# A change to a kernel

A Trainium2 kernel in raw Bass. Each change is traced through the code before it is run; then its result is given, and at the end why.

## The inputs

From the reference program:

~~~python
kernel_name = 'mk_xattn_ffn_d1_seqx_r2_94b504'
~~~

The reference program's inputs, by name, type and shape:

~~~text
x: float32 [32, 256, 512]
ctx_1024: float32 [32, 256, 512]
mask_BxS2_bf1: bool [32, 256]
mask_BxSxS2_bk0: bool [32, 256, 256]
L0_xattn_Wq: float32 [512, 512]
L0_xattn_Wk: float32 [512, 512]
L0_xattn_Wv: float32 [512, 512]
L0_xattn_Wo: float32 [512, 512]
L0_ffn_tile_sigs: float32 [8, 32]
L0_ffn_W: float32 [8, 512, 512]
L0_ffn_b: float32 [8, 512]
~~~

## The kernel

This version passes the check below. Parts that the changes do not touch are left out, as marked.

~~~python
from contextlib import ExitStack
import numpy as np
import concourse.bass as bass
from concourse import mybir
F32 = mybir.dt.float32
F32R = mybir.dt.float32r
I32 = mybir.dt.int32
U32 = mybir.dt.uint32
U8 = mybir.dt.uint8
U16 = mybir.dt.uint16
BF16 = mybir.dt.bfloat16
ALU = mybir.AluOpType
ACT = mybir.ActivationFunctionType
AX = mybir.AxisListType
P = 128
B, S, DM = 32, 256, 512
H, DH = 16, 32
KC = DM // P
# ... lines 19 to 26 left out
NE, DP = 8, 32
PB = P // B
NR = (S + NE * (PB - 1)) // PB
# ... lines 30 to 35 left out
def wait_alone(eng, sem, value, passed):
    wait(eng, sem, value)
    if not isinstance(value, int):
        eng.sem_inc(passed, 1)
def wait(eng, sem, value):
    if isinstance(value, int) and value <= 0:
        return
    eng.wait_ge(sem, value)
# ... lines 44 to 66 left out
        self.groups = B // nb
# ... lines 68 to 82 left out
class Short:
    def __init__(self):
        self.nb, self.c = 2, 4
# ... lines 86 to 92 stand in the diff
            return stack.enter_context(nc.sbuf_tensor(name, shape, dt))
        def sem(name):
            return top.enter_context(nc.semaphore(name))
        pS = top.enter_context(nc.psum_tensor("pS", [P, 2, 2 * 512], F32))
        pT = top.enter_context(nc.psum_tensor("pT", [P, 2, 512], F32))
        pA = top.enter_context(nc.psum_tensor("pA", [P, 2, 512], F32))
        ident = sb("ident", [P, P])
        neg_half = sb("neg_half", [P, 1])
        gather_rows = sb("gather_rows", [P, NR], I32)
        scatter_rows = sb("scatter_rows", [P, NR], I32)
# ... lines 103 to 113 stand in the diff
        w_hi["o"] = sb("wo_hi", [P, KC, DM], F32R, attn_stack)
        w_lo["o"] = sb("wo_lo", [P, KC, DM], F32R, attn_stack)
        FULL = f = Form(1, NBLKS)
        st = ExitStack()
# ... lines 118 to 124 left out
        f.x_sb = sb("x_f", [P, f.c, DM], F32, st)
# ... lines 126 to 129 left out
        f.bias = sb("bias_f", [P, f.c, f.nbk, BK], F32, st)
# ... lines 131 to 134 left out
        f.vd = sb("vd_f", [P, f.slots, H // 2, 2 * DH], F32, st)
        f.s_sb = sb("s_f", [P, f.nbk, H * BK], F32, st)
        f.row = sb("row_f", [P, 2, 4, H], F32, st)
        f.pt = sb("pt_f", [P, f.nbk, H // 2, P], F32, st)
# ... lines 139 to 145 stand in the diff
        SHORT = h = Short()
        st = ExitStack()
# ... lines 148 to 156 left out
        h.bias = sb("bias", [P, 2 * h.c, BK], F32, st)
# ... lines 158 to 165 left out
        h.x_sb = sb("x", [P, 2 * h.c, DM], F32, st)
# ... lines 167 to 170 left out
        h.row = sb("row", [P, h.c, 4, H], F32, st)
# ... lines 172 to 181 left out
        r1 = sb("r1", [P, 3, 2], F32, prep)
# ... lines 183 to 192 left out
        h.s_sb = sb("s", [P, h.c, H * BK], F32, st)
# ... lines 194 to 200 stand in the diff
        c_before, c_expert, c_first, c_upto, c_batch, c_pos = columns(choose, CHOOSE)
        c_slot, c_block = columns(slots, SLOTS)
        attn_stack.close()
# ... lines 204 to 210 stand in the diff
        def part_of(t, n):
            return wf_hl[:, t, n * KC * DM:(n + 1) * KC * DM]
        def load_expert(sp, t):
            sp.dma_start(part_of(t, 1).bitcast(F32).rearrange("p (c n) -> p c n", c=KC),
# ... lines 215 to 223 stand in the diff
        mask_loaded = sem("mask_loaded")
# ... lines 225 to 232 left out
        wo_loaded = sem("wo_loaded")
# ... lines 234 to 236 left out
        w_lo_ready = {n: sem(f"w{n}_lo_ready") for n in "qkvo"}
        bias_loaded = sem("bias_loaded")
        pool_passed, dve_passed, sync_passed = sem("pool_passed"), sem("dve_passed"), sem("sync_passed")
# ... lines 240 to 242 left out
        rv = sem("route_vector")
        rp = sem("route_product")
        FOUND = 3 + 5
        MATCHED = FOUND + 10
# ... lines 247 to 274 left out
        y_stat_ready = sem("y_stat_ready")
# ... lines 276 to 281 stand in the diff
        xt_lo_ready = sem("xt_lo_ready")
# ... lines 283 to 318 left out
        all_a_drained = [sem(f"all_a_drained_{b}") for b in range(2)]
# ... lines 320 to 328 stand in the diff
                row = sp.snap(g * (c * P) + q * P) if not isinstance(g, int) else g * c * P + q * P
                if not (isinstance(g, int) and g == 0):
                    b, count = f.output_read(g - 1, q)
                    wait(sp, all_a_drained[b], count)
                sp.dma_start(f.x_sb[:, q, :], x[bass.ds(row, P), :]).then_inc(all_x_loaded[q], 16)
# ... lines 334 to 343 left out
            def load_mask(g):
                b0 = first_batch(g)
                wait_alone(sp, all_bias_ready, g * c, sync_passed)
                for n in range(f.nbk):
                    sp.dma_start(f.mask_u8[:, :, n, :],
                                 mask[f.first_block + n, :, bass.ds(b0, f.nb)].rearrange("p b q k -> p (b q) k"))\
                        .then_inc(all_mask_in, 16)
# ... lines 351 to 358 stand in the diff
                for q in range(c):
                    load_x(i, q)
# ... lines 361 to 367 stand in the diff
            sp.wait_ge(all_q_done, f.groups * KC)
            sp.wait_ge(all_v_done, f.groups * f.nt)
# ... lines 370 to 376 stand in the diff
                wait(pool, all_ctx_hi_ready, g + 1)
                pool.tensor_tensor(f.ctx_lo[:].rearrange("p c s k -> p s c k"), f.ctx_raw[:],
                                   f.ctx_hi[:].bitcast(F32).rearrange("p c s k -> p s c k"), ALU.subtract)\
                    .then_inc(all_ctx_lo_ready, 1)
            def rstd(g, q):
                n = g * c + q
                wait_alone(pool, all_mom_ready, n + 1, pool_passed)
                pool.tensor_scalar(f.rstd[:, q, 0:1], f.mom[:, q, 1:2], EPS, None, ALU.add).then_inc(all_var_ready, 1)
                pool.wait_ge(all_var_ready, n + 1)
                pool.tensor_tensor(f.rstd[:, q, 1:2], f.rstd[:, q, 0:1], neg_half[:], ALU.pow).then_inc(all_rstd_ready, 1)
                wait_alone(pool, all_rstd_ready, n + 1, pool_passed)
                pool.tensor_scalar(f.rstd[:, q, 2:3], f.mom[:, q, 0:1], f.rstd[:, q, 1:2], -1.0,
# ... lines 389 to 400 stand in the diff
                wait(pool, all_s_drained, g * (c * f.nbk))
                wait_alone(pool, all_pad_ready, g + 1, pool_passed)
                for q in range(c):
                    pool.tensor_scalar(f.bias[:, q].rearrange("p n k -> p (n k)"),
                                       f.mask_u8[:, q].rearrange("p n k -> p (n k)"),
                                       f.pad_big[:, q:q + 1], -BIG, ALU.mult, ALU.add).then_inc(all_bias_ready, 1)
# ... lines 407 to 418 left out
        def full_scalar(act, f):
# ... lines 420 to 465 left out
            def normalise(g, q):
                n = g * c + q
                wait(act, all_shift_ready, n + 1)
                wait(act, all_xt_done, n + 1 - c)
                act.activation(f.xn[:, q, :], f.x_sb[:, q, :], ACT.Identity, bias=f.rstd[:, q, 2:3],
                               scale=f.rstd[:, q, 1:2]).then_inc(all_xn_ready, 1)
# ... lines 472 to 490 left out
                    ot_high(i, q)
# ... lines 492 to 498 stand in the diff
            dve.memset(f.kd[:], 0.0).then_inc(all_zeroed, 1)
            dve.memset(f.vd[:], 0.0).then_inc(all_zeroed, 1)
            def moments(g, q):
                n = g * c + q
                dve.wait_ge(all_x_loaded[q], 16 * g + 16)
                dve.bn_stats(f.stat[:, q, :], f.x_sb[:, q, :]).then_inc(all_stat_ready, 1)
# ... lines 505 to 507 left out
            def xt_low(g, q):
                dve.wait_ge(all_xt_hi_ready, g * c + q + 1)
                t = slice(q * P, (q + 1) * P)
                dve.tensor_tensor(f.xt_lo[:, :, t], pT[:, q % 2, :].rearrange("p (c n) -> p c n", c=KC),
                                  f.xt_hi[:, :, t].bitcast(F32), ALU.subtract).then_inc(all_t_drained[q % 2], 2)
            def mask_scores(i, q):
# ... lines 514 to 516 left out
                for k in range(f.nbk):
                    u = n * f.nbk + k
                    dve.wait_ge(all_s_done, u + 1)
                    ring = (q * f.nbk + k) % 2
# ... lines 521 to 532 left out
            def row_sums(i, q):
# ... lines 534 to 540 left out
                dve.reciprocal(f.row[:, q % 2, 3, :], f.row[:, q % 2, 2, :]).then_inc(all_inv_ready, 1)
            def o_scale(i, q):
# ... lines 543 to 547 left out
                dve.tensor_tensor(f.o_sb[:].rearrange("p (h e) -> p h e", h=H),
                                  pA[:, b, :].rearrange("p (h e) -> p h e", h=H),
                                  f.row[:, q % 2, 3, :].unsqueeze(2).broadcast_to([P, H, DH]), ALU.mult)\
                    .then_inc(all_a_drained[b], 1)
            def ot_low(i, q):
                dve.wait_ge(ot_hi_ready, i * c + q + 1)
                dve.tensor_tensor(f.ot_lo[:].rearrange("p c n -> p (c n)"), pT[:, q % 2, :],
                                  f.ot_hi[:].rearrange("p c n -> p (c n)").bitcast(F32), ALU.subtract)\
                    .then_inc(all_t_drained[q % 2], 2)
# ... lines 557 to 569 stand in the diff
            def group(i):
# ... lines 571 to 587 left out
        def full_tensor(pe, f):
# ... lines 589 to 643 left out
            def scores(i, q):
                for n in range(f.nbk):
                    u = (i * c + q) * f.nbk + n
                    ring = (q * f.nbk + n) % 2
                    wait(pe, all_s_drained, u - 1)
                    for m in range(KC):
# ... lines 650 to 653 left out
                        for g2 in range(2):
                            half = slice(g2 * 64, (g2 + 1) * 64)
# ... lines 656 to 712 left out
        def short_sync(sp, h):
# ... lines 714 to 720 left out
            def load_x(t):
                r = t % (2 * h.c)
                wait(sp, added, t + 1 - 2 * h.c)
                sp.dma_start(h.x_sb[:, r, :], x[t * P:(t + 1) * P, :]).then_inc(x_loaded[r], 16)
            def load_mask(g):
                b0 = h.nb * g
                wait(sp, bias_ready, h.c * g)
                sp.dma_start(h.mask_u8[:], mask[NBLKS - 1, :, b0:b0 + h.nb].rearrange("p b q k -> p (b q) k"))\
# ... lines 729 to 736 stand in the diff
            for c in range(KC):
# ... lines 738 to 752 left out
            load_x(2)
# ... lines 754 to 762 stand in the diff
                    g, q = divmod(t, h.c)
                    if q == 0 and g + 2 < h.groups:
# ... lines 765 to 772 left out
                    if t == h.tiles - 5:
                        sp.wait_ge(kt_done, h.groups)
                        sp.wait_ge(q_done, KC * h.groups)
                        sp.wait_ge(v_done, h.groups)
                        load_expert_set(sp, FIRST_FREE)
                    if t == h.tiles - 2:
                        sp.wait_ge(s_done, h.tiles)
                        sp.wait_ge(s_drained, h.tiles)
                        load_expert_set(sp, LATER_FREE)
                store_y(h.tiles - 2)
                sp.wait_ge(op_done, h.tiles)
# ... lines 784 to 790 stand in the diff
                pool.wait_ge(ctx_hi_ready, g + 1)
                pool.tensor_tensor(h.ctx_lo[:, g % 2].rearrange("p c s k -> p s c k"), h.ctx_raw[:],
                                   h.ctx_hi[:, g % 2].bitcast(F32).rearrange("p c s k -> p s c k"), ALU.subtract)\
# ... lines 794 to 799 left out
            def rstd(t):
# ... lines 801 to 803 left out
                pool.tensor_scalar(r[:, 0:1], h.mom[:, t % h.c, 1:2], EPS, None, ALU.add).then_inc(var_ready, 1)
                pool.wait_ge(var_ready, t + 1)
                pool.tensor_tensor(r[:, 1:2], r[:, 0:1], neg_half[:], ALU.pow).then_inc(rstd_ready, 1)
# ... lines 807 to 818 stand in the diff
                wait(pool, s_drained, h.c * (g - 1))
                pool.wait_ge(pad_ready, g + 1)
                for q in range(h.c):
                    pool.tensor_scalar(h.bias[:, (h.c * g + q) % (2 * h.c), :], h.mask_u8[:, q, :],
                                       h.pad_big[:, q:q + 1], -BIG, ALU.mult, ALU.add).then_inc(bias_ready, 1)
# ... lines 824 to 829 left out
            pool.memset(neg_half[:], -0.5).then_inc(half_set, 1)
# ... lines 831 to 835 left out
            mask_bias(0)
# ... lines 837 to 842 stand in the diff
                .then_inc(w_lo_ready["o"], 1)
            xt_low(1)
            normalise_p(0)
            def tiles():
                for t in range(h.tiles):
# ... lines 848 to 856 left out
                    if q == 1 and g + 2 < h.groups:
# ... lines 858 to 863 stand in the diff
                        ins.then_inc(wf_lo_pool, 1)
# ... lines 865 to 871 stand in the diff
                return pS[:, 1, b * 512:(b + 1) * 512]
            def ctx_high(g):
                act.wait_ge(ctx_loaded, 16 * h.nb * (g + 1))
                wait(act, v_done, g - 1)
                act.copy(h.ctx_hi[:, g % 2].rearrange("p c s k -> p s c k"), h.ctx_raw[:]).then_inc(ctx_hi_ready, 1)
            def xt_high(g):
                act.wait_ge(xt_loaded, 16 * (g + 1))
                wait(act, q_done, KC * g)
                for k in range(KC):
                    act.copy(h.xt_hi[:, k, :], h.xt_raw[:, k, :]).then_inc(xt_hi_ready, 1)
            def k_copy(g):
                act.wait_ge(k_done, g + 1)
                act.copy(h.k_sb[:], bank(0)).then_inc(q_drained[0], 1)
# ... lines 885 to 902 left out
            def q_copy(g, m):
                act.wait_ge(q_done, KC * g + m + 1)
                act.copy(h.qt[:, g % 2, m, :], bank(m % 2)).then_inc(q_drained[m % 2], 1)
            def exps(t):
# ... lines 907 to 909 left out
                act.activation(p, p, ACT.Exp, scale=h.rstd[:, t % h.c, 2:3]).then_inc(exp_ready, 1)
            def pt_copy(t):
                for b in range(2):
                    act.wait_ge(pt_done, 2 * t + b + 1)
                    act.copy(h.pt[:, 4 * b:4 * b + 4, :].rearrange("p r n -> p (r n)"), pT[:, b, :]).then_inc(p_copied, 1)
            def ot_high(t):
# ... lines 916 to 921 stand in the diff
            act.dma_start(sig[:], sigs_t).then_inc(chosen_loaded, 16)
            act.dma_start(pe_sb[:], pe_t).then_inc(chosen_loaded, 16)
            act.dma_start(choose[:], choose_d).then_inc(chosen_loaded, 16)
            act.dma_start(ident[:], ident_d).then_inc(ident_loaded, 16)
# ... lines 926 to 936 left out
            act.copy(w_hi["v"][:].rearrange("p c n -> p (c n)"), wv_raw[:]).then_inc(w_hi_ready["v"], 1)
# ... lines 938 to 949 left out
            def tiles():
                for t in range(h.tiles):
# ... lines 952 to 973 left out
                    if q == 2 and g + 2 < h.groups:
                        k_copy(g + 2)
# ... lines 976 to 984 stand in the diff
            def moments(t):
                r = t % (2 * h.c)
                dve.wait_ge(x_loaded[r], 16 * (t // (2 * h.c) + 1))
                dve.bn_stats(h.stat[:, t % 2, :], h.x_sb[:, r, :]).then_inc(stat_ready, 1)
# ... lines 989 to 991 left out
            def mask_scores(t):
# ... lines 993 to 1004 left out
                dve.scalar_tensor_tensor(p, h.row[:, t % h.c, 0, :].unsqueeze(2).broadcast_to([P, H, BK]), FLOOR, p,
                                         ALU.max, ALU.subtract).then_inc(shifted, 1)
            def row_sums(t):
                row = h.row[:, t % h.c]
                dve.wait_ge(exp_ready, t + 1)
                dve.tensor_reduce(row[:, 1, :], h.s_sb[:, t % h.c, :].rearrange("p (h k) -> p h k", h=H),
                                  AX.X, ALU.add).then_inc(sum_ready, 1)
                dve.wait_ge(sum_ready, t + 1)
                dve.tensor_scalar(row[:, 2, :], row[:, 1, :], TINY, None, ALU.max).then_inc(floored, 1)
                dve.wait_ge(floored, t + 1)
                dve.reciprocal(row[:, 3, :], row[:, 2, :]).then_inc(inv_ready, 1)
            def ot_low(t):
                dve.wait_ge(ot_hi_ready, t + 1)
                dve.tensor_tensor(h.ot_lo[:].rearrange("p c n -> p (c n)"), pA[:, 0, :],
                                  h.ot_hi[:].rearrange("p c n -> p (c n)").bitcast(F32), ALU.subtract)\
# ... lines 1020 to 1031 stand in the diff
            step = [0]
            def done(ins):
                step[0] += 1
                ins.then_inc(rv, 1)
                dve.wait_ge(rv, step[0])
            def low(n, raw):
                dve.wait_ge(w_hi_ready[n], 1)
                dve.tensor_tensor(w_lo[n][:].rearrange("p c n -> p (c n)"), raw[:],
                                  w_hi[n][:].rearrange("p c n -> p (c n)").bitcast(F32), ALU.subtract)\
                    .then_inc(w_lo_ready[n], 1)
            def low_part(n, raw, c):
                dve.wait_ge(w_hi_ready[n], c + 1)
                dve.tensor_tensor(w_lo[n][:, c, :], raw[:, c * DM:(c + 1) * DM], w_hi[n][:, c, :].bitcast(F32), ALU.subtract)\
                    .then_inc(w_lo_ready[n], 1)
# ... lines 1046 to 1086 left out
            done(dve.tensor_tensor(match[:, :, 1, :], match[:, :, 0, :], halves_wide(c_pos, PB * NR), ALU.mult))
            dve.wait_ge(mask_loaded, 16)
            dve.tensor_reduce(early[:], mask_early[:].rearrange("p k n -> p (k n)").bitcast(U32), AX.X, ALU.max)\
# ... lines 1090 to 1095 stand in the diff
            done(dve.tensor_copy(expert_of[:], started[:]))
            low("v", wv_raw)
            dve.wait_ge(early_sum, 1)
            dve.tensor_scalar(short_flag[:], pA[0:1, 1, 300:301], 0.0, None, ALU.is_equal).then_inc(flag_ready, 1)
# ... lines 1100 to 1127 left out
        def short_tensor(pe, h):
# ... lines 1129 to 1137 left out
            def project_k(g):
                pe.wait_ge(ctx_lo_ready, g + 1)
                dst = free_bank(0, 3 * g)
# ... lines 1141 to 1145 left out
            def transpose_k(g):
                dst = free_bank(1, 4 * g)
# ... lines 1148 to 1153 left out
            def project_q(g, m):
                if g > 0:
                    pe.wait_ge(xt_lo_ready, KC * (g + 1))
                dst = free_bank(m % 2, (3 * g + 1, 4 * g + 1, 3 * g + 2, 4 * g + 2)[m])
# ... lines 1158 to 1164 left out
            def project_v(g):
                dst = free_bank(1, 4 * g + 3)
# ... lines 1167 to 1171 left out
            def scores(t):
# ... lines 1173 to 1177 left out
                for m in range(KC):
                    for g2 in range(2):
                        half = slice(g2 * 64, (g2 + 1) * 64)
# ... lines 1181 to 1246 left out
            def tiles():
                for t in range(h.tiles):
# ... lines 1249 to 1264 left out
                    if q == 3 and g + 2 < h.groups:
                        transpose_k(g + 2)
                        project_q(g + 2, 0)
# ... lines 1268 to 1381 stand in the diff
                for c in range(KC):
                    for m, (a, part) in enumerate(((hi, 0), (hi, 1), (lo, 0))):
                        o = (part * KC + c) * DM
                        w = wf_hl[:, bass.ds(e, 1), o:o + DM].rearrange("p a n -> p (a n)")
                        mm = pe.matmul(pA[:, r % 2, :], a[:, c * P:(c + 1) * P], w,
# ... lines 1387 to 1408 stand in the diff
                for r in range(3):
                    eng.wait_ge(x_loaded[r], 16)
                eng.wait_ge(ident_loaded, 16)
                eng.wait_ge(zeroed, 4)
                eng.wait_ge(bias_ready, SHORT.c)
                eng.wait_ge(mom_ready, 3)
                eng.wait_ge(scale_ready, 2)
                eng.wait_ge(ctx_lo_ready, 2)
                eng.wait_ge(xt_lo_ready, 2 * KC)
                eng.wait_ge(w_lo_ready["k"], KC)
                eng.wait_ge(w_lo_ready["q"], KC)
                eng.wait_ge(w_lo_ready["v"], 1)
                eng.wait_ge(w_lo_ready["o"], 1)
                eng.wait_ge(q_drained[0], 5)
                eng.wait_ge(q_drained[1], 5)
                eng.wait_ge(s_done, 2)
# ... lines 1425 to 1431 stand in the diff
                with eng.If(short == 1):
                    short_part()
                with eng.Else():
                    prologue_over(eng)
                    full_part(eng, FULL)
# ... lines 1437 to 1442 stand in the diff
                experts_gpsimd(pool)
# ... lines 1444 to 1455 left out
def position_table():
    pos = np.arange(S, dtype=np.float32)[:, None]
    div = np.exp(np.arange(0, DP, 2, dtype=np.float32) * np.float32(-np.log(10000.0) / DP))
    ang = (pos * div).astype(np.float32)
    pe = np.zeros((S, DP), np.float32)
# ... lines 1461 to 1466 stand in the diff
    slot = np.concatenate([PB * np.arange(NR) + i for i in range(PB)])
    place = np.stack([(p // B == i) for i in range(PB)]).astype(np.float32)
    upto = (np.arange(NE)[None, :] < np.arange(NE)[:, None]).astype(np.float32)
    rows = lambda v: np.broadcast_to(np.asarray(v, np.float32)[None, :], (P, len(v)))
# ... lines 1471 to 1475 left out
def kernel(**inputs):
# ... lines 1477 to 1484 left out
    rows = np.concatenate([np.arange(h * DH, (h + 1) * DH) for h in head_order])
    choose, slots, place = route_tables()
    arrays = {
        "x": a["x"].reshape(B * S, DM),
        "x_t": a["x"].reshape(B // 2, 2 * S, KC, P).transpose(0, 3, 2, 1),
        "ctx_t": ctx_t,
        "mask": mask,
# ... lines 1492 to 1498 stand in the diff
        "slots": slots,
# ... lines 1500 to 1512 left out
~~~

## The check

Each version is built for the chip and then run in the instruction-level simulator with its race detector on. The run must end, and the outputs must be finite and agree with the reference within bounds. A version can fail by a data race, a semaphore race, a deadlock, NaN or inf, wrong values, a read of memory that it has not written, or a refusal by the build. The simulator fills memory that was never written with NaN and refuses most reads of bytes that still belong to an earlier tile.

## Change 1, to the kernel above

~~~diff
--- before.py
+++ after.py
@@ -86,7 +86,8 @@
         self.groups = B // self.nb
         self.tiles = self.groups * self.c
 def kernel_program(nc, x, x_t, ctx_t, mask, pad, wq, wk, wv, wo, sigs_t, wf, bf, ident_d, choose_d, slots_d, place_d, pe_t, out):
-    x1 = nc.dram_tensor("x1_scratch", (B * S, DM + 2), F32, kind="Internal").ap()
+    y_rows = nc.dram_tensor("y_scratch", (B * S, DM), F32, kind="Internal").ap()
+    x_quarters = nc.dram_tensor("x_scratch", (KC * B, S, P), F32, kind="Internal").ap()
     top = ExitStack()
     with top:
         def sb(name, shape, dt=F32, stack=top):
@@ -103,11 +104,16 @@
         expert_of = sb("expert_of", [1, NR], I32)
         short_flag = sb("short_flag", [1, 1], I32)
         ones = sb("ones", [P, P])
+        expert_at = sb("expert_at", [P, 2], I32)
+        bias_at = sb("bias_at", [P, 2, DM])
         late_raw = ExitStack()
         wv_raw = sb("wv_raw", [P, KC * DM], F32, late_raw)
         wo_raw = sb("wo_raw", [P, KC * DM], F32, late_raw)
         late_raw.close()
-        bias_all = sb("bias_all", [P, NE, DM])
+        y_sb = sb("y", [P, 2, DM + 2])
+        y_biased = sb("y_biased", [P, 2, DM])
+        y_normal = sb("y_normal", [P, 2, DM])
+        sb("rest_of_late_raw", [P, 2 * DM])
         attn_stack = ExitStack()
         w_hi = {n: sb(f"w{n}_hi", [P, KC, DM], F32R, attn_stack) for n in "qkv"}
         w_lo = {n: sb(f"w{n}_lo", [P, KC, DM], F32R, attn_stack) for n in "qkv"}
@@ -139,7 +145,6 @@
         f.o_sb = sb("o_f", [P, DM], F32, st)
         f.ot_hi = sb("ot_hi_f", [P, KC, P], F32R, st)
         f.ot_lo = sb("ot_lo_f", [P, KC, P], F32R, st)
-        f.y_sb = sb("y_f", [P, 2, DM + 2], F32, st)
         f.y_stat = sb("y_stat_f", [P, 2, 6], F32, st)
         f.y_mom = sb("y_mom_f", [P, 2, 2], F32, st)
         st.close()
@@ -194,7 +199,6 @@
         h.pt = sb("pt", [P, H // 2, P], F32, st)
         h.ot_hi = sb("ot_hi", [P, KC, P], F32R, st)
         h.ot_lo = sb("ot_lo", [P, KC, P], F32R, st)
-        h.y_sb = sb("y", [P, 2, DM + 2], F32, st)
         h.y_stat = sb("y_stat", [P, 2, 6], F32, st)
         h.y_mom = sb("y_mom", [P, 2, 2], F32, st)
         st.close()
@@ -204,7 +208,8 @@
         wf_hl = sb("wf_hl", [P, NE, 2 * KC * DM], F32R)
         FIRST_FREE, LATER_FREE, LAST_FREE = (0, 1, 2, 4, 5), (6, 7), (3,)
         wf_loaded = [sem(f"wf_loaded_{t}") for t in range(NE)]
-        wf_hi_ready = [sem(f"wf_hi_ready_{t}") for t in range(NE)]
+        wf_hi_ready = sem("wf_hi_ready")
+        HIGH_ORDER = (0, 2, 1, 4, 5, 6, 7, 3)
         wf_lo_pool = sem("wf_lo_pool")
         wf_lo_dve = sem("wf_lo_dve")
         wf_lo_ready = sem("wf_lo_ready")
@@ -215,9 +220,9 @@
                          wf[t].rearrange("(c p) n -> p c n", p=P)).then_inc(wf_loaded[t], 16)
         def expert_high(act, t):
             act.wait_ge(wf_loaded[t], 16)
-            act.copy(part_of(t, 0), part_of(t, 1).bitcast(F32)).then_inc(wf_hi_ready[t], 1)
+            act.copy(part_of(t, 0), part_of(t, 1).bitcast(F32)).then_inc(wf_hi_ready, 1)
         def expert_low(eng, t, first=0, last=KC - 1):
-            eng.wait_ge(wf_hi_ready[t], 1)
+            eng.wait_ge(wf_hi_ready, HIGH_ORDER.index(t) + 1)
             part = slice(first * DM, (last + 1) * DM)
             return eng.tensor_tensor(part_of(t, 1)[:, part], part_of(t, 1)[:, part].bitcast(F32),
                                      part_of(t, 0)[:, part].bitcast(F32), ALU.subtract)
@@ -276,6 +281,8 @@
         y_mom_ready = sem("y_mom_ready")
         y_var_ready = sem("y_var_ready")
         y_ready = sem("y_ready")
+        y_biased_ready = sem("y_biased_ready")
+        y_normal_ready = sem("y_normal_ready")
         xt_hi_ready = sem("xt_hi_ready")
         y_stored = [sem(f"y_stored_{b}") for b in range(2)]
         xt_loaded = sem("xt_loaded")
@@ -320,9 +327,12 @@
         def load_expert_set(sp, experts):
             for t in experts:
                 load_expert(sp, t)
-        def load_bias(sp):
-            sp.dma_start(bias_all[:].rearrange("p t n -> p (t n)"),
-                         bf.rearrange("(a t) n -> a (t n)", a=1).broadcast_to([P, NE * DM])).then_inc(bias_loaded, 16)
+        def store_rows(sp, rows, batch, half, ring):
+            sp.dma_start(y_rows[rows, :], y_biased[:, ring, :]).then_inc(y_stored[ring], 16)
+            dst = x_quarters.rearrange("(i b) s f -> b s i f", i=KC)
+            sp.dma_start(dst[batch, half * P:(half + 1) * P] if isinstance(batch, int) else
+                         dst[batch, half * P:(half + 1) * P].rearrange("a s i f -> (a s) i f"),
+                         y_normal[:, ring, :].rearrange("p (i f) -> p i f", i=KC)).then_inc(y_stored[ring], 16)
         def full_sync(sp, f):
             c = f.c
             def load_x(g, q):
@@ -351,8 +361,9 @@
                 sp.dma_start(f.pad_u8[:], pad[:, bass.ds(b0, f.nb)].rearrange("p b q -> p (b q)")).then_inc(all_mask_in, 16)
             def store_y(i, q):
                 row = sp.snap(i * (c * P) + q * P) if not isinstance(i, int) else i * c * P + q * P
-                sp.wait_ge(y_ready, i * c + q + 1)
-                sp.dma_start(x1[bass.ds(row, P), :], f.y_sb[:, q % 2, :]).then_inc(y_stored[q % 2], 16)
+                sp.wait_ge(y_biased_ready, i * c + q + 1)
+                sp.wait_ge(y_normal_ready, i * c + q + 1)
+                store_rows(sp, bass.ds(row, P), i if isinstance(i, int) else bass.ds(i, 1), q, q)
             def group(i):
                 load_ctx(i)
                 load_mask(i)
@@ -361,7 +372,6 @@
                 for q in range(c):
                     store_y(i, q)
             group(0)
-            load_bias(sp)
             with sp.Fori(1, f.groups) as i:
                 group(i)
             sp.wait_ge(all_kt_done, f.groups * f.nt)
@@ -370,7 +380,7 @@
             sp.wait_ge(op_done, f.groups * c)
             load_expert_set(sp, FIRST_FREE + LATER_FREE + LAST_FREE)
             for b in range(2):
-                sp.wait_ge(y_stored[b], 16 * f.groups * c // 2)
+                sp.wait_ge(y_stored[b], 32 * f.groups * c // 2)
         def full_gpsimd(pool, f):
             c = f.c
             def ctx_low(g):
@@ -389,12 +399,17 @@
                                    ALU.mult, ALU.mult).then_inc(all_shift_ready, 1)
             def y_rstd(i, q):
                 n = i * c + q
-                y = f.y_sb[:, q % 2, :]
+                y = y_sb[:, q % 2, :]
                 wait_alone(pool, y_mom_ready, n + 1, pool_passed)
                 pool.tensor_copy(y[:, DM:DM + 1], f.y_mom[:, q % 2, 0:1])
                 pool.tensor_scalar(f.y_mom[:, q % 2, 1:2], f.y_mom[:, q % 2, 1:2], EPS, None, ALU.add).then_inc(y_var_ready, 1)
                 pool.wait_ge(y_var_ready, n + 1)
                 pool.tensor_tensor(y[:, DM + 1:DM + 2], f.y_mom[:, q % 2, 1:2], neg_half[:], ALU.pow).then_inc(y_ready, 1)
+                wait_alone(pool, y_ready, n + 1, pool_passed)
+                wait_alone(pool, y_stored[q], 32 * i, pool_passed)
+                pool.tensor_scalar(y_normal[:, q, :], y[:, 0:DM], y[:, DM:DM + 1], y[:, DM + 1:DM + 2],
+                                   ALU.subtract, ALU.mult).then_inc(y_normal_ready, 1)
+                pool.tensor_tensor(y_biased[:, q, :], y[:, 0:DM], bias_at[:, q, :], ALU.add).then_inc(y_biased_ready, 1)
             def mask_bias(g):
                 wait_alone(pool, all_mask_in, 16 * (f.nbk + 1) * (g + 1), pool_passed)
                 pool.tensor_scalar(f.pad_big[:], f.pad_u8[:], BIG, None, ALU.mult).then_inc(all_pad_ready, 1)
@@ -492,7 +507,7 @@
             group(0)
             with act.Fori(1, f.groups) as i:
                 group(i)
-            for t in FIRST_FREE + LATER_FREE + LAST_FREE:
+            for t in HIGH_ORDER:
                 expert_high(act, t)
         def full_vector(dve, f):
             c = f.c
@@ -557,13 +572,13 @@
             def residual(i, q):
                 b, _ = f.output_read(i, q)
                 dve.wait_ge(op_done, i * c + q + 1)
-                wait(dve, y_stored[q % 2], 16 * (i * (c // 2) + q // 2))
-                dve.tensor_tensor(f.y_sb[:, q % 2, 0:DM], pA[:, b, :], f.x_sb[:, q, :], ALU.add).then_inc(all_a_drained[b], 1)
+                wait(dve, y_stored[q % 2], 32 * (i * (c // 2) + q // 2))
+                dve.tensor_tensor(y_sb[:, q % 2, 0:DM], pA[:, b, :], f.x_sb[:, q, :], ALU.add).then_inc(all_a_drained[b], 1)
             def y_moments(i, q):
                 n = i * c + q
                 b, count = f.output_read(i, q)
                 dve.wait_ge(all_a_drained[b], count)
-                dve.bn_stats(f.y_stat[:, q % 2, :], f.y_sb[:, q % 2, 0:DM]).then_inc(y_stat_ready, 1)
+                dve.bn_stats(f.y_stat[:, q % 2, :], y_sb[:, q % 2, 0:DM]).then_inc(y_stat_ready, 1)
                 wait(dve, y_ready, n - 1)
                 wait_alone(dve, y_stat_ready, n + 1, dve_passed)
                 dve.bn_aggr(f.y_mom[:, q % 2, :], f.y_stat[:, q % 2, :]).then_inc(y_mom_ready, 1)
@@ -729,8 +744,9 @@
                     .then_inc(mask_in, 16)
                 sp.dma_start(h.pad_u8[:], pad[:, b0:b0 + h.nb].rearrange("p b q -> p (b q)")).then_inc(mask_in, 16)
             def store_y(t):
-                sp.wait_ge(y_ready, t + 1)
-                sp.dma_start(x1[t * P:(t + 1) * P, :], h.y_sb[:, t % 2, :]).then_inc(y_stored[t % 2], 16)
+                sp.wait_ge(y_biased_ready, t + 1)
+                sp.wait_ge(y_normal_ready, t + 1)
+                store_rows(sp, slice(t * P, (t + 1) * P), t // 2, t % 2, t % 2)
             def load_w(raw, w, loaded, c):
                 sp.dma_start(raw[:, c * DM:(c + 1) * DM], w[c * P:(c + 1) * P, :]).then_inc(loaded, 16)
             load_ctx(0)
@@ -754,9 +770,6 @@
             def tiles():
                 for t in range(3, 2 * h.c):
                     load_x(t)
-                sp.wait_ge(w_lo_ready["v"], 1)
-                sp.wait_ge(w_lo_ready["o"], 1)
-                load_bias(sp)
                 each_tile()
             def each_tile():
                 for t in range(h.tiles):
@@ -784,7 +797,7 @@
                 load_expert_set(sp, LAST_FREE)
                 store_y(h.tiles - 1)
                 for b in range(2):
-                    sp.wait_ge(y_stored[b], 16 * h.tiles // 2)
+                    sp.wait_ge(y_stored[b], 32 * h.tiles // 2)
             return tiles
         def short_gpsimd(pool, h):
             def ctx_low(g):
@@ -807,12 +820,18 @@
                 pool.wait_ge(rstd_ready, t + 1)
                 pool.tensor_scalar(r[:, 2:3], r[:, 1:2], -SCALE, None, ALU.mult).then_inc(scale_ready, 1)
             def y_rstd(t):
-                y, m = h.y_sb[:, t % 2, :], h.y_mom[:, t % 2, :]
+                y, m = y_sb[:, t % 2, :], h.y_mom[:, t % 2, :]
                 pool.wait_ge(y_mom_ready, t + 1)
-                pool.tensor_copy(y[:, DM:DM + 1], m[:, 0:1])
                 pool.tensor_scalar(m[:, 1:2], m[:, 1:2], EPS, None, ALU.add).then_inc(y_var_ready, 1)
-                pool.wait_ge(y_var_ready, t + 1)
-                pool.tensor_tensor(y[:, DM + 1:DM + 2], m[:, 1:2], neg_half[:], ALU.pow).then_inc(y_ready, 1)
+                pool.wait_ge(y_var_ready, 2 * t + 1)
+                pool.tensor_tensor(y[:, DM + 1:DM + 2], m[:, 1:2], neg_half[:], ALU.pow).then_inc(y_var_ready, 1)
+                pool.wait_ge(y_var_ready, 2 * t + 2)
+                pool.tensor_scalar(y[:, DM:DM + 1], m[:, 0:1], y[:, DM + 1:DM + 2], -1.0, ALU.mult, ALU.mult)\
+                    .then_inc(y_ready, 1)
+            def add_bias(t):
+                wait(pool, y_stored[t % 2], 32 * (t // 2))
+                pool.tensor_tensor(y_biased[:, t % 2, :], y_sb[:, t % 2, 0:DM], bias_at[:, t % 2, :], ALU.add)\
+                    .then_inc(y_biased_ready, 1)
             def mask_bias(g):
                 pool.wait_ge(mask_in, 32 * (g + 1))
                 pool.tensor_scalar(h.pad_big[:], h.pad_u8[:], BIG, None, ALU.mult).then_inc(pad_ready, 1)
@@ -837,6 +856,10 @@
             pool.wait_ge(half_set, 1)
             rstd(0)
             rstd(1)
+            pool.wait_ge(rv, MATCHED + 1)
+            for n in range(2):
+                pool.indirect_dma_start(bias_at[:, n, :], None, bf,
+                                        bass.IndirectOffsetOnAxis(ap=expert_at[:, n:n + 1], axis=0)).then_inc(bias_loaded, 16)
             pool.wait_ge(w_hi_ready["o"], 1)
             pool.tensor_tensor(w_lo["o"][:].rearrange("p c n -> p (c n)"), wo_raw[:],
                                w_hi["o"][:].rearrange("p c n -> p (c n)").bitcast(F32), ALU.subtract)\
@@ -858,6 +881,10 @@
                         ctx_low(g + 2)
                     if q == 2 and g + 2 < h.groups:
                         xt_low(g + 2)
+                    if t == 2:
+                        pool.wait_ge(bias_loaded, 32)
+                    if t >= 2:
+                        add_bias(t - 2)
                     if t == h.tiles - 2:
                         for c in range(KC):
                             ins = expert_low(pool, 0, c, c)
@@ -865,7 +892,9 @@
                 expert_low(pool, 1, 0, 0)
                 expert_low(pool, 1, 1, 1).then_inc(wf_lo_pool, 1)
                 y_rstd(h.tiles - 2)
+                add_bias(h.tiles - 2)
                 y_rstd(h.tiles - 1)
+                add_bias(h.tiles - 1)
             return tiles
         def short_scalar(act, h):
             def bank(b):
@@ -916,6 +945,12 @@
                 act.wait_ge(pv_done, t + 1)
                 wait(act, op_done, t)
                 act.copy(h.ot_hi[:].rearrange("p c n -> p (c n)"), pA[:, 0, :]).then_inc(ot_hi_ready, 1)
+            def y_normalise(t):
+                y = y_sb[:, t % 2, :]
+                act.wait_ge(y_ready, t + 1)
+                wait(act, y_stored[t % 2], 32 * (t // 2))
+                act.activation(y_normal[:, t % 2, :], y[:, 0:DM], ACT.Identity, bias=y[:, DM:DM + 1],
+                               scale=y[:, DM + 1:DM + 2]).then_inc(y_normal_ready, 1)
             def w_high(n, raw, loaded, c):
                 act.wait_ge(loaded, 16)
                 act.copy(w_hi[n][:, c, :], raw[:, c * DM:(c + 1) * DM]).then_inc(w_hi_ready[n], 1)
@@ -976,9 +1011,14 @@
                     if q == 3 and g + 2 < h.groups:
                         kt_copy(g + 2)
                         q_copy(g + 2, 0)
+                    if t >= 2:
+                        y_normalise(t - 2)
                     if t == h.tiles - 2:
                         expert_high(act, 1)
-                for t in (4, 5, 6, 7, 3):
+                y_normalise(h.tiles - 2)
+                expert_high(act, 4)
+                y_normalise(h.tiles - 1)
+                for t in (5, 6, 7, 3):
                     expert_high(act, t)
             return tiles
         def short_vector(dve, h):
@@ -1020,12 +1060,13 @@
                     .then_inc(ot_lo_ready, 1)
             def residual(t):
                 dve.wait_ge(op_done, t + 1)
-                wait(dve, y_stored[t % 2], 16 * (t // 2))
-                dve.tensor_tensor(h.y_sb[:, t % 2, 0:DM], pA[:, 1, :], h.x_sb[:, t % (2 * h.c), :], ALU.add)\
+                wait(dve, y_normal_ready, t - 1)
+                wait(dve, y_biased_ready, t - 1)
+                dve.tensor_tensor(y_sb[:, t % 2, 0:DM], pA[:, 1, :], h.x_sb[:, t % (2 * h.c), :], ALU.add)\
                     .then_inc(added, 1)
             def y_moments(t):
                 dve.wait_ge(added, t + 1)
-                dve.bn_stats(h.y_stat[:, t % 2, :], h.y_sb[:, t % 2, 0:DM]).then_inc(y_stat_ready, 1)
+                dve.bn_stats(h.y_stat[:, t % 2, :], y_sb[:, t % 2, 0:DM]).then_inc(y_stat_ready, 1)
                 wait(dve, y_ready, t - 1)
                 dve.wait_ge(y_stat_ready, t + 1)
                 dve.bn_aggr(h.y_mom[:, t % 2, :], h.y_stat[:, t % 2, :]).then_inc(y_mom_ready, 1)
@@ -1090,6 +1131,7 @@
                 .then_inc(early_max, 1)
             moments(0)
             moments(1)
+            done(dve.tensor_scalar(expert_at[:], r1[:, 1, :], float(2 * NE), None, ALU.add))
             done(dve.tensor_tensor(expert_f[:], c_block[0:1, :].unsqueeze(2).broadcast_to([1, NR, NE - 1]),
                                    starts[0:1, 1:NE].unsqueeze(1).broadcast_to([1, NR, NE - 1]), ALU.is_ge))
             done(dve.tensor_reduce(started[:], expert_f[:], AX.X, ALU.add))
@@ -1268,114 +1310,105 @@
                 project_o(h.tiles - 1)
             return tiles
         R = 6
-        xg = sb("xg", [P, R, DM + 2])
-        xb = sb("xb", [P, 2, DM])
-        xn2 = sb("xn2", [P, 2, DM])
+        xq = sb("xq", [P, R, DM])
+        yg = sb("yg", [P, R, DM])
+        x2t = sb("x2t", [P, 2, DM])
         x2_hi = sb("x2_hi", [P, 2, DM], F32R)
         x2_lo = sb("x2_lo", [P, 2, DM], F32R)
         y2 = sb("y2", [P, 3, DM])
-        xb_ready = sem("xb_ready")
         gathered = [sem(f"gathered_{r}") for r in range(R)]
-        xn2_ready = sem("xn2_ready")
-        x2t_done = sem("x2t_done")
+        quartered = [sem(f"quartered_{r}") for r in range(R)]
+        x2t_ready = sem("x2t_ready")
         x2_hi_ready = sem("x2_hi_ready")
         x2_lo_ready = sem("x2_lo_ready")
         f_done = sem("f_done")
         y2_ready = sem("y2_ready")
-        scattered = [sem(f"scattered_{r}") for r in range(R)]
+        scattered = [sem(f"scattered_{r}") for r in range(3)]
+        def experts_sync(sp):
+            def gather_quarters(j):
+                r = j % R
+                wait(sp, x2t_ready, j + 1 - R)
+                for n in range(PB):
+                    s = sp.value_load(gather_rows[n * B:n * B + 1, j:j + 1], min_val=0, max_val=S - 1)
+                    sp.dma_start(xq[:, r, n * P:(n + 1) * P],
+                                 x_quarters[:, bass.ds(s, 1), :].rearrange("p a f -> p (a f)")).then_inc(quartered[r], 16)
+            for j in range(NR):
+                gather_quarters(j)
         def experts_gpsimd(pool):
             last_row = pool.to_reg(B * S - 1)
             def gather(j):
                 r = j % R
                 wait(pool, y2_ready, j + 1 - R)
-                pool.indirect_dma_start(xg[:, r, :], None, x1,
+                pool.indirect_dma_start(yg[:, r, :], None, y_rows,
                                         bass.IndirectOffsetOnAxis(ap=gather_rows[:, j:j + 1], axis=0))\
                     .then_inc(gathered[r], 16)
             def scatter(j):
                 pool.wait_ge(y2_ready, j + 1)
                 pool.indirect_dma_start(out, bass.IndirectOffsetOnAxis(ap=scatter_rows[:, j:j + 1], axis=0),
                                         y2[:, j % 3, :], None, bounds_check=last_row, oob_is_err=False)\
-                    .then_inc(scattered[j % R], 16)
+                    .then_inc(scattered[j % 3], 16)
             for b in range(2):
-                pool.wait_ge(y_stored[b], 16 * SHORT.tiles // 2)
+                pool.wait_ge(y_stored[b], 32 * SHORT.tiles // 2)
             for j in range(R - 1):
                 gather(j)
             for j in range(NR):
                 if j + R - 1 < NR:
                     gather(j + R - 1)
                 scatter(j)
-            for r in range(R):
-                pool.wait_ge(scattered[r], 16 * len(range(r, NR, R)))
+            for r in range(3):
+                pool.wait_ge(scattered[r], 16 * len(range(r, NR, 3)))
         def experts_scalar(act):
             def high(j):
-                act.wait_ge(x2t_done, j + 1)
+                act.wait_ge(x2t_ready, j + 1)
                 wait(act, f_done, j - 1)
-                act.copy(x2_hi[:, j % 2, :], pT[:, j % 2, :]).then_inc(x2_hi_ready, 1)
+                act.copy(x2_hi[:, j % 2, :], x2t[:, j % 2, :]).then_inc(x2_hi_ready, 1)
             for j in range(NR):
                 high(j)
         def experts_vector(dve):
-            def add_bias(j):
-                e = dve.value_load(expert_of[0:1, j:j + 1], min_val=0, max_val=NE - 1)
-                dve.tensor_tensor(xb[:, j % 2, :], xg[:, j % R, 0:DM],
-                                  bias_all[:, bass.ds(e, 1), :].rearrange("p a n -> p (a n)"), ALU.add)\
-                    .then_inc(xb_ready, 1)
-            def normalise(j):
+            def transpose(j):
                 r = j % R
-                wait(dve, x2t_done, j - 1)
-                dve.wait_ge(gathered[r], 16 * (j // R) + 16)
-                dve.tensor_scalar(xn2[:, j % 2, :], xg[:, r, 0:DM], xg[:, r, DM:DM + 1], xg[:, r, DM + 1:DM + 2],
-                                  ALU.subtract, ALU.mult).then_inc(xn2_ready, 1)
+                dve.wait_ge(quartered[r], 16 * PB * (j // R) + 16 * PB)
+                wait(dve, x2_lo_ready, j - 1)
+                dve.transpose(x2t[:, j % 2, :].rearrange("p (c g b) -> p c g b", c=KC, g=PB),
+                              xq[:, r, :].rearrange("p (g c a) -> p c g a", g=PB, c=KC)).then_inc(x2t_ready, 1)
             def low(j):
                 dve.wait_ge(x2_hi_ready, j + 1)
-                dve.tensor_tensor(x2_lo[:, j % 2, :], pT[:, j % 2, :], x2_hi[:, j % 2, :].bitcast(F32), ALU.subtract)\
+                dve.tensor_tensor(x2_lo[:, j % 2, :], x2t[:, j % 2, :], x2_hi[:, j % 2, :].bitcast(F32), ALU.subtract)\
                     .then_inc(x2_lo_ready, 1)
             def finish(j):
                 dve.wait_ge(f_done, j + 1)
                 if j >= 3:
-                    dve.wait_ge(scattered[(j - 3) % R], 16 * ((j - 3) // R) + 16)
-                dve.wait_ge(xb_ready, j + 1)
-                dve.tensor_tensor(y2[:, j % 3, :], pA[:, j % 2, :], xb[:, j % 2, :], ALU.add).then_inc(y2_ready, 1)
-            dve.wait_ge(bias_loaded, 16)
+                    dve.wait_ge(scattered[j % 3], 16 * (j // 3))
+                dve.wait_ge(gathered[j % R], 16 * (j // R) + 16)
+                dve.tensor_tensor(y2[:, j % 3, :], pA[:, j % 2, :], yg[:, j % R, :], ALU.add).then_inc(y2_ready, 1)
             dve.wait_ge(wf_lo_pool, 2)
             dve.wait_ge(wf_lo_dve, 2)
             dve.sem_inc(wf_lo_ready, 3)
             expert_low(dve, 4)
             expert_low(dve, 5)
-            normalise(0)
-            normalise(1)
+            transpose(0)
+            transpose(1)
             expert_low(dve, 6)
             low(0)
-            add_bias(0)
             for j in range(NR):
                 if j + 1 < NR:
                     low(j + 1)
                 if j + 2 < NR:
-                    normalise(j + 2)
+                    transpose(j + 2)
                 if j == 0:
                     expert_low(dve, 7)
                     expert_low(dve, 3).then_inc(wf_lo_ready, NE - 3)
                 finish(j)
-                if j + 1 < NR:
-                    add_bias(j + 1)
         def experts_tensor(pe):
             def at(k, n):
-                return R * k + n, n % R, k + n // R
-            def is_block(k, n):
-                return not isinstance(k, int) or 0 <= R * k + n < NR
-            def transpose(k, n):
-                j, r, turn = at(k, n)
-                pe.wait_ge(xn2_ready, j + 1)
-                wait(pe, x2_lo_ready, j - 1)
-                for c in range(KC):
-                    mm = pe.transpose(pT[:, r % 2, c * P:(c + 1) * P], xn2[:, r % 2, c * P:(c + 1) * P], ident[:])
-                mm.then_inc(x2t_done, 1)
+                return R * k + n, n % R
             def expert(k, n):
-                j, r, turn = at(k, n)
+                j, r = at(k, n)
                 e = pe.value_load(expert_of[0:1, bass.ds(j, 1)], min_val=0, max_val=NE - 1)
                 pe.wait_ge(wf_lo_ready, e + 1)
                 return e
             def product(k, n, e):
-                j, r, turn = at(k, n)
+                j, r = at(k, n)
                 wait(pe, y2_ready, j - 1)
                 pe.wait_ge(x2_lo_ready, j + 1)
                 hi, lo = x2_hi[:, r % 2, :], x2_lo[:, r % 2, :]
@@ -1387,22 +1420,14 @@
                                        start=(c == 0 and m == 0), stop=(c == KC - 1 and m == 2))
                 mm.then_inc(f_done, 1)
             def body(k, n):
-                first = isinstance(k, int) and R * k + n == 0
-                if first:
-                    transpose(k, n + 1)
-                if is_block(k, n):
-                    e = expert(k, n)
-                if is_block(k, n + 1) and not first:
-                    transpose(k, n + 1)
-                if is_block(k, n):
-                    product(k, n, e)
-            turns = (NR - 5 - 1) // R
-            for n in range(-1, R):
+                product(k, n, expert(k, n))
+            turns = NR // R
+            for n in range(R):
                 body(0, n)
             with pe.Fori(1, turns) as k:
                 for n in range(R):
                     body(k, n)
-            for n in range(NR + 1 - R * turns):
+            for n in range(NR - R * turns):
                 body(turns, n)
         with nc.Block() as block:
             def prologue_over(eng):
@@ -1425,7 +1450,8 @@
                 eng.wait_ge(shifted, 2)
                 eng.wait_ge(exp_ready, 1)
                 eng.wait_ge(p_ready, 1)
-                eng.wait_ge(rv, MATCHED + 7)
+                eng.wait_ge(rv, MATCHED + 8)
+                eng.wait_ge(bias_loaded, 32)
             def either(eng, short_part, full_part):
                 eng.wait_ge(flag_ready, 1)
                 short = eng.value_load(short_flag[0:1, 0:1], min_val=0, max_val=1)
@@ -1437,6 +1463,7 @@
             @block.sync
             def _(sp):
                 either(sp, short_sync(sp, SHORT), full_sync)
+                experts_sync(sp)
             @block.gpsimd
             def _(pool):
                 either(pool, short_gpsimd(pool, SHORT), full_gpsimd)
@@ -1461,6 +1488,9 @@
     pe[:, 0::2] = np.sin(ang)
     pe[:, 1::2] = np.cos(ang)
     return np.ascontiguousarray(pe.T)
+def quarter_rows():
+    c, i, n = np.meshgrid(np.arange(KC), np.arange(KC), np.arange(DH), indexing="ij")
+    return (P * i + DH * c + n).reshape(-1)
 def route_tables():
     p = np.arange(P)
     before = (p[:, None] < p[None, :]).astype(np.float32)
@@ -1492,7 +1522,7 @@
         "pad": pad,
         "wq": a["L0_xattn_Wq"][rows].T, "wk": a["L0_xattn_Wk"][rows].T, "wv": a["L0_xattn_Wv"].T, "wo": a["L0_xattn_Wo"].T,
         "sigs_t": a["L0_ffn_tile_sigs"].T,
-        "wf": a["L0_ffn_W"].transpose(0, 2, 1),
+        "wf": a["L0_ffn_W"].transpose(0, 2, 1)[:, quarter_rows(), :],
         "bf": a["L0_ffn_b"],
         "ident": np.eye(P, dtype=np.float32),
         "choose": choose,
~~~

### Trace

1. Hunks in order.
- DRAM: `x1` is replaced by `y_rows` (8192×512) and `x_quarters` (128×256×128).
- SBUF: new `expert_at`, `bias_at`; `bias_all` (16 KiB) is replaced by `y_sb`, `y_biased`, `y_normal`, `rest_of_late_raw`, allocated after `late_raw.close()`; `f.y_sb` and `h.y_sb` are removed.
- `wf_hi_ready` becomes one counter, indexed by `HIGH_ORDER`.
- New semaphores `y_biased_ready`, `y_normal_ready`; `store_rows` issues two DMAs per tile, so `y_stored` counts 32; `load_bias` is removed.
- Full path: pool `y_rstd` writes `y_normal` and `y_biased`; `residual` waits 32.
- Short path: `y_rstd` raises `y_var_ready` twice; new `add_bias`, `y_normalise`, gather of `bias_at`; `residual` drops `y_stored` for two ready counters; one more `done` step.
- Expert phase: new `experts_sync`, `xq`, `yg`, `x2t`, `dve.transpose`; PE transposes removed; `scattered` has 3 entries; PE loop bounds change.
- `prologue_over` waits change; the host permutes the rows of `wf`.

2. Constants: PB = 4, NR = (256 + 24) // 4 = 70, KC = 4, SHORT groups 16, tiles 64, R = 6. `turns` = 11, tail 70 − 66 = 4: blocks 0..69, each once.

3. Bytes after `late_raw.close()`: y_sb 4112, y_biased 4096, y_normal 4096, rest 4096, total 16400, the span of `wv_raw` and `wo_raw` (16384) plus 16. `y_sb` lies over `wv_raw`; `y_biased` and most of `y_normal` lie over its second half; the last 16 bytes of `y_normal` (12288..12304 is past 8192, so in fact all of 8208..12304) lie over `wo_raw`. Are the raw readers finished? The removed sync waits on `w_lo_ready["v"]` and `["o"]` go away. DVE `residual(0)` waits `op_done` ≥ 1, which follows the o projection that needs `w_lo["o"]`, and a PV product that needs v. The PE waits on `w_lo_ready` are in left-out lines. Pool and ACT writes come after `y_mom_ready`/`y_ready`, downstream of that residual. The full path waits both in `prologue_over`.

4. Does the `bias_at` gather read the right step? `pool.wait_ge(rv, MATCHED + 1)`; the printed `done(... match[:, :, 1, :] ...)` precedes the new `done(expert_at)` with no printed `done` between. The prologue count rises 7 → 8, consistent with one insertion. Whether the match step is number 18 lies in left-out lines, as does the meaning of `r1[:, 1, :] + 16`. Both gathers share `bias_loaded`, and only the full 32 is awaited, which is safe. Pool waits it at t == 2, directly before `add_bias(0)`.

5. `HIGH_ORDER` against ACT issue. Short: expert 1 at t = 62, and after the loop 4, 5, 6, 7, 3, matching entries 3..7; 0 and 2 are in left-out lines. ScalarE is strict FIFO per the Trainium skill (PSUM — Partial Sum Buffer), and all increments come from it. Full uses the tuple itself.

6. Short `y_rstd(t)`: `y_var_ready` goes 2t+1, 2t+2; t = 63 gives 127, 128. It writes −mean·rstd to column 512 and rstd to 513, and `y_normalise` computes scale·y + bias, the same normalisation. These writes overwrite the slot that `y_normalise(t−2)` reads: `y_mom_ready` t+1 follows `residual(t)`, which waits `y_normal_ready` ≥ t−1. Closed by that wait.

7. `add_bias(t)` has no wait on `added`. Is it ordered after `residual(t)`? At the tail it follows `y_rstd` of the same tile, which waits `y_mom_ready`. The tail calls `y_rstd(62)`, `y_rstd(63)`, so the loop covers `y_rstd(t−2)` at trip t; its place is in left-out lines 848–856, which precede the added block. So `pool.wait_ge(y_mom_ready, t + 1)` has passed before `add_bias(t − 2)` of trip t.

8. Can the short path cycle? `residual(t)` needs `add_bias(t−2)` (pool trip t) and `y_normalise(t−2)` (ACT trip t end). These need `residual(t−2)`, `y_rstd(t−2)` and `y_stored` for tile t−4. The old wait needed the store of t−2, itself after `y_rstd(t−2)` in pool trip t, so pool lag is unchanged. ACT adds a dependence at the end of trip t; `ot_high(t)` must precede `op_done(t)` anyway, and ACT's `wait(act, op_done, t)` needs only tile t−1. At the tail, `expert_high(act, 1)` comes after `y_normalise(60)`; its load waits on `kt_done`, `q_done` and `v_done`, behind `store_y(57)`. `expert_high(act, 4)` precedes `y_normalise(63)`, and its load was issued at t = 59. No cycle in the printed lines.

9. `y_stored` with two DMAs per tile. t = 2 waits 32 on ring 0. Could tile 2's stores fill the count? They need `y_biased_ready` and `y_normal_ready` ≥ 3, raised by the very waiters. `add_bias(2)` passes at 32 before either of tile 2's stores exists, since `store_y` waits for both. Final: 32·64//2 = 1024 per ring.

10. Full path: c = 2 by `ring = q`. Pool waits `y_ready` n+1 before reading its own columns, and `y_stored[q]` ≥ 32i before overwriting. DVE's `residual` waits 32i, which implies pool's reads of the previous group finished. The `tensor_copy` of the mean carries no increment, but later pool instructions do and the `y_ready` wait follows; same partitions, same core.

11. `experts_sync` reads `x_quarters` after the `y_stored` waits ending both sync paths. `value_load` of `gather_rows` at partitions 0, 32, 64, 96: the writer's lines are left out; sync has passed all stores, far behind DVE's routing. `max_val=S − 1` holds if partition n·32 is batch 0, since row = 256·b + s; `place` uses `p // B == i`, so the slot is p // 32 and the batch p % 32. `xq` reuse: j = 6 waits `x2t_ready` ≥ 1. `quartered[0]` waits 64, 128; the next four DMAs wait for the transpose, so counts cannot mix. `xq` aliasing of attention buffers is covered by all stores being done. 280 register loads on sync: the Trainium skill does not say whether they are freed.

12. Layout. `xq` partition i·32+b, column g·128+c·32+a holds feature 128i+32c+a of slot g. The 32×32 block transpose, which the Trainium skill (VectorE: DVE Perf Modes) gives as DVE's only form, puts at partition i·32+a, column c·128+g·32+b that value. `quarter_rows` entry c·128+i·32+n = 128i+32c+n matches. Output token g·32+b matches the gather partition. Both operands are fp32 SBUF, three free dims.

13. DVE order: `transpose(j+2)` waits `x2_lo_ready` ≥ j+1, so `low(j)` and through it `high(j)` are done with that slot. `low(j)` overwrites `x2_lo` after `x2_hi_ready`, itself after `f_done` ≥ j−1. `finish(69)` waits `scattered[0]` ≥ 368, reached by scatters 0..66 (23). `scatter(j)` waits for `finish(j)`, so one scatter per semaphore is in flight. Padding slots read `yg` rows that are all written.

14. Weighing. No printed line shows a race, cycle or index error. The riskiest new access is `add_bias` reading `y_sb` over the old `wv_raw` bytes, closed by `pool.wait_ge(y_mom_ready, t + 1)`. Residual risks are the builder's handling of the strided transpose and the `rv` count. The forecast is a pass.

Verdict before the run: it passes the check (chance of passing: 62 in 100).

### Result

The version passed the check.

## Why change 1 passed

A near version failed with a data race:

~~~text
RaceCondition: Single-core race (core 0)
WRITE(wq_hi) without proper synchronization with prior op WRITE(wo_raw) that updates wo_loaded to 16, but this WRITE only waited on wo_loaded >= 0. The prior op is SDMA packets on HWDGE queue of SP (qSPDynamicHW) engines 0,1,2,3,4,5,6,7,8,9,10,11,12,13,14,15 (#21 on engine 0).
Prior Instruction I-74 :  SP DMACopy out=[dt.float32@wo_raw_set:[[2048, 128], [512, 4], [1, 512]]] in=[dt.float32@in_wo_set:[[512, 128], [65536, 4], [1, 512]]] queue=qSPDynamicHW mode=Copy oob_is_err=True cce_op=AluOpType.bypass single_packet=False ant_dge_precooked=True  update:S[wo_loaded]+=16
[cut]
~~~

From that version to this one (the hunks that bear on the fault; 10 others are left out):

~~~diff
--- before.py
+++ after.py
@@ -114,5 +114,5 @@
         y_biased = sb("y_biased", [P, 2, DM])
         y_normal = sb("y_normal", [P, 2, DM])
-        sb("rest_of_late_raw", [P, DM])
+        sb("rest_of_late_raw", [P, 2 * DM])
         attn_stack = ExitStack()
         w_hi = {n: sb(f"w{n}_hi", [P, KC, DM], F32R, attn_stack) for n in "qkv"}
~~~

The tightest place is the SBUF layout after `late_raw.close()`. `wv_raw` and `wo_raw` take 8192 bytes each per partition, 16384 together. The tensors allocated next reuse those bytes. `y_sb` (4112), `y_biased` (4096), `y_normal` (4096) and `sb("rest_of_late_raw", [P, 2 * DM])` (4096) add up to 16400, so `w_hi["q"]` starts past the end of `wo_raw`, as it did behind the removed `bias_all` (16384).

The near version had `[P, DM]` there, 2048 bytes, for a total of 14352. `wq_hi` then began inside `wo_raw` and covered its last 2032 bytes, counting sizes without padding. The message names that pair: a write of `wq_hi` that waited only on `wo_loaded >= 0`, against the SP DMA I-74 that fills `wo_raw`.

The rule comes from the code and the message: an access to a tensor placed over released bytes needs an order against every access under the old name to the same bytes, if either of the two writes. The y buffers have one, since their first write, `residual(0)`, waits `op_done`, downstream of `w_lo["v"]` and `w_lo["o"]`; TensorE's waits on them are not printed. The prologue write of `wq_hi` has no such order, so only the filler's size protects it. On a chip the overlap would likely corrupt one of the two weights (not run).

The trace in hindsight. Step 3 decided it: 16400 bytes cover the 16384 of the raw weights. It checked only the y buffers, never stating that this total keeps `wq_hi` off `wo_raw`, and step 14 named `add_bias` as riskiest instead.

Step 3's "most of `y_normal` lie over its second half" is false: counting sizes without padding, `y_normal` spans 8208..12304, wholly over `wo_raw`, as that step then corrected. Step 9's "waits for both" is true and protects each waiter: a tile's stores need pool's own `y_biased_ready` increment and ACT's own `y_normal_ready` increment, so they cannot fill the count that either one awaits.

Steps 3, 4, 5, 7, 8, 10 and 11 rested on left-out lines. The pass settles, for the check only, the `rv` count that pool waits for, the strided `dve.transpose` and the 280 `value_load` calls.

To carry over. When tensors that follow a closed allocation scope are replaced or resized, add up their bytes against the released span and find which tensor comes next. If that tensor is written while the released buffers are still being loaded or read, the total must keep those writes off the bytes in use, or the two must be ordered, as by a wait.
